# A change to a kernel

A Trainium2 kernel in raw Bass. Each change is traced through the code before it is run; then its result is given, and at the end why.

## The inputs

From the reference program:

~~~python
kernel_name = 'mk_seq_postln_d2_jaxref_r4_7ae0bc'
~~~

The reference program's inputs, by name, type and shape:

~~~text
L0_attn_x: float32 [2, 1024, 512]
L0_attn_cos: float32 [1024, 32]
L0_attn_sin: float32 [1024, 32]
L0_attn_Wq: float32 [512, 512]
L0_attn_Wk: float32 [512, 512]
L0_attn_Wv: float32 [512, 512]
L0_attn_Wo: float32 [512, 512]
L0_ffn_gate_up_packed: int32 [2816, 64]
L0_ffn_gate_up_scales: float16 [4, 2816]
L0_ffn_down_packed: int32 [512, 176]
L0_ffn_down_scales: float16 [11, 512]
L1_attn_Wq: float32 [32, 512]
L1_attn_Wk: float32 [32, 512]
L1_attn_Wog: float32 [512, 512]
L1_attn_Wig: float32 [512, 512]
L1_attn_Wo: float32 [512, 512]
L1_attn_g_norm_w: float32 [512]
L1_ffn_router_weight: float32 [512]
L1_ffn_router_bias: float32 [1]
L1_ffn_w1: float32 [512, 2048]
L1_ffn_b1: float32 [2048]
L1_ffn_w2: float32 [2048, 512]
L1_ffn_b2: float32 [512]
~~~

## The kernel

This version passes the check below. Parts that the changes do not touch are left out, as marked.

~~~python
from contextlib import ExitStack
import concourse.bass as bass
from concourse import mybir
F32 = mybir.dt.float32
F32R = mybir.dt.float32r
F16 = mybir.dt.float16
I32 = mybir.dt.int32
U16 = mybir.dt.uint16
ALU = mybir.AluOpType
ACT = mybir.ActivationFunctionType
AX = mybir.AxisListType
ds = bass.ds
P = 128
NB = 2
T = 1024
C = 512
KC = C // P
BLK = 512
TB = BLK // P
NBLK = NB * T // BLK
HEADS = 16
DH = C // HEADS
# ... lines 23 to 53 left out
class Constants:
    def __init__(self, nc, ctx):
        def sb(name, shape, dt=F32):
            return ctx.enter_context(nc.sbuf_tensor(name, shape, dt))
        self.ident = sb("ident", [P, P])
        self.ones = sb("ones", [P, P])
        self.before = sb("before", [P, P])
        self.head_mask = sb("head_mask", [P, P])
        self.upto = sb("upto", [P, P])
# ... lines 63 to 95 left out
class Carried:
    def __init__(self, nc, ctx):
        self.nc = nc
        size = 202 * 1024 + 64
        self.at = aligned(nc.sbuf_base)
        ctx.enter_context(nc.sbuf_tensor("arena", [P, size // 4], F32))
        self.ps = ctx.enter_context(nc.psum_tensor("ps", [P, 8, 512], F32))
        put = self.put
# ... lines 104 to 117 left out
    def put(self, name, shape, at, dt=F32):
        return self.nc.alloc_sbuf_tensor_at(name, shape, dt, offset=self.at + int(at * 1024))
def linear_attention(nc, x_in, xT, wT, gu_packed, gu_scales, dn_packed, dn_scales, dn_parts, carried, const):
    ctx, sems = ExitStack(), []
    ctx.callback(clear_semaphores, nc, sems)
    with ctx:
        def sb(name, shape, dt=F32):
            return ctx.enter_context(nc.sbuf_tensor(name, shape, dt))
        def sem(name):
            sems.append(nc.alloc_semaphore(name))
            return sems[-1]
        put = carried.put
# ... lines 130 to 170 left out
        ps = carried.ps
        KV, SMALL, PROJ, GROUP, ROWS_T = 0, 1, 4, 4, 0
# ... lines 173 to 188 left out
        s_xtl = sem("a_xt_lo_done")
# ... lines 190 to 227 left out
        s_qh = sem("a_q_hi_done")
        s_ql = sem("a_q_lo_done")
        s_y = sem("a_out_projected")
        s_r = sem("a_residual_added")
# ... lines 232 to 235 left out
        s_ft = sem("a_ffn_xt_transposed")
# ... lines 237 to 249 left out
        def _(sp):
# ... lines 251 to 267 left out
            def rows_of(n, tiles, s):
                first, last = TB * n + tiles[0], TB * n + tiles[-1] + 1
# ... lines 270 to 312 left out
        def _(act):
            def x_high(n):
# ... lines 315 to 317 left out
                cols = slice(2 * P, BLK) if n == 0 else slice(0, BLK)
# ... lines 319 to 433 left out
        def _(dve):
# ... lines 435 to 440 left out
            def x_low(n):
                dve.wait_ge(s_xth, n + 1)
                cols = slice(2 * P, BLK) if n == 0 else slice(0, BLK)
# ... lines 444 to 470 left out
            def kv_blocks(b):
                sums = ps[:, KV, 0:KC * (DH + 1)].rearrange("p (g e) -> p g e", g=KC)
                mask = const.head_mask[:, :].rearrange("p (h e) -> p h e", e=DH)
# ... lines 474 to 641 left out
        def _(pe):
# ... lines 643 to 646 left out
            def tile_kv(b, n, weights=(WK, WV)):
                i = NT * b + n
                h, t = n // TB, n % TB
                bank = PROJ + 2 * (n % 2)
# ... lines 651 to 805 left out
class FinishRows:
    def __init__(self, nc, x, y, junk, const, sb, sem):
        self.x, self.y, self.junk, self.const = x, y, junk, const
# ... lines 809 to 816 left out
        self.s_ye = sem("y_copied")
# ... lines 818 to 820 left out
        self.s_r = sem("fresidual_added")
# ... lines 822 to 848 left out
    def statistics(self, dve, b, t):
        dve.wait_ge(self.s_r, TB * b + t + 1)
# ... lines 851 to 854 left out
    def variance(self, dve, b):
# ... lines 856 to 860 left out
        dve.tensor_scalar(self.var[:, :], self.mv[:, :, 1], LN_EPS, None, ALU.add).then_inc(self.s_var, 1)
    def inverse_std(self, pool, b):
        pool.wait_ge(self.s_var, b + 1)
        pool.tensor_tensor(self.rstd[:, :], self.var[:, :], self.const.minus_half[:, :], ALU.pow).then_inc(self.s_rstd, 1)
# ... lines 865 to 871 left out
    def normalise(self, dve, b, t):
# ... lines 873 to 875 left out
        dve.tensor_scalar(x[:, t, :], x[:, t, :], self.mv[:, t, 0:1], self.rstd[:, t:t + 1], ALU.subtract,
                          ALU.mult).then_inc(self.s_out, 1)
HALF = 64
DK = 32
# ... lines 880 to 885 left out
def feed_forward_to_end(nc, carried, dn_packed, dn_parts, wqkT, wogT, wigT, woT, norm_w, router_w, router_b, x3, score,
# ... lines 887 to 889 left out
    with ctx:
        def sb(name, shape, dt=F32):
            return ctx.enter_context(nc.sbuf_tensor(name, shape, dt))
        def sem(name):
            sems.append(nc.alloc_semaphore(name))
            return sems[-1]
        WQK, WIG, WOG, WO = range(4)
        NW = 4
        REP = P // DK
        w_cols = [P, C, C, C]
        put = carried.put
# ... lines 901 to 906 left out
        acc = [[put(f"acc{part}_{i}", [P, BLK], 160 + 4 * part + 2 * i) for i in range(2)] for part in range(2)]
# ... lines 908 to 920 left out
        o_hi = put("o_hi", [P, KC, BLK], 132, F32R)
        o_lo = put("o_lo", [P, KC, BLK], 140, F32R)
        o_f = put("o_f", [P, KC, BLK], 160)
# ... lines 924 to 935 stand in the diff
        soft = put("soft", [P, TB, REP, DK], 194)
        decay = put("decay", [P, 4, TB, DK], 196)
        qx, qs, kx, ks = (put(name, [P, TB, DK], 198 + i / 2) for i, name in enumerate(("qx", "qs", "kx", "ks")))
        k_pair = put("k_pair", [P, TB, 2, DK], 200)
        q_pair = put("q_pair", [P, TB, 2, DK], 201)
# ... lines 941 to 972 left out
        scores = [put("scores0", [P, T], 152), put("scores1", [P, T], 104)]
# ... lines 974 to 985 left out
        row = [sb(f"row{b}", [P, NT8], I32) for b in range(NB)]
# ... lines 987 to 994 left out
        p_st = put("p_st", [P, 2, 6], 150 + 4 / 8)
        p_mv = [put(f"p_mv{i}", [P, 2, 2], 150 + (5 + i) / 8) for i in range(2)]
        p_var = [put(f"p_var{i}", [P, 2], 150 + (7 + i) / 8) for i in range(2)]
# ... lines 998 to 1004 stand in the diff
        LATE_Y = 1
        s_nw = sem("norm_w_loaded")
# ... lines 1007 to 1013 left out
        s_xtl = sem("bxt_lo_done")
# ... lines 1015 to 1026 left out
        s_sp = sem("softplus_done")
        s_sum = sem("gate_sums_done")
        s_dec = sem("decays_done")
# ... lines 1030 to 1043 stand in the diff
        s_ott = sem("o_transposed")
        s_oh = sem("o_hi_done")
        s_ol = sem("o_lo_done")
        s_of = sem("o_joined")
        s_go = sem("go_done")
        s_sg = sem("gsilu_done")
# ... lines 1050 to 1056 left out
        s_r = sem("gresidual_added")
# ... lines 1058 to 1129 left out
        rows = FinishRows(nc, x, y_sb, f_junk, const, sb, sem)
        block = ctx.enter_context(nc.Block())
        LAST = NBLK - 1
# ... lines 1133 to 1138 left out
            return NBLK if j == FRONT_X else None
        def unit(b, j, part):
            return 2 * (IT * b + j) + part
# ... lines 1142 to 1162 stand in the diff
        routed = score[:, TB:TB + NB * NT8]
        def raw(n):
            w = m_raw[n % SLOTS][:, :, :]
# ... lines 1166 to 1174 left out
        def _(sp):
# ... lines 1176 to 1189 left out
            sp.dma_start(w_raw[WQK][:, :, 0:2 * DK], wqkT).then_inc(s_w[WQK], 16)
            sp.dma_start(w_raw[WQK][:, :, 2 * DK:P], wqkT).then_inc(s_w[WQK], 16)
# ... lines 1192 to 1203 left out
            def chunk(n):
# ... lines 1205 to 1208 left out
                elif n == 2:
                    sp.wait_ge(s_su, TB * NBLK)
# ... lines 1211 to 1249 left out
        def _(act):
            def weight_high(i):
                act.wait_ge(s_w[i], 32 if i == WQK else 16)
                act.activation(w_hi[i][:, :, :], w_raw[i][:, :, :], ACT.Copy).then_inc(s_wh, 1)
            def x_high(k, c):
                act.wait_ge(s_tp, KC * (k - 1) + c + 1)
                act.activation(xt_hi[k % 2][:, c, :], ps[:, x_bank(k, c), :], ACT.Copy).then_inc(s_xth, 1)
# ... lines 1257 to 1262 left out
            def first_group(b, j, part):
# ... lines 1264 to 1269 left out
                act.activation(acc[part][u // 2 % 2][:, :], ps[:, FG, :], ACT.Copy, scale=gu_scale[:, part * IT + j, 0:1]).then_inc(s_g0, 1)
# ... lines 1271 to 1276 left out
            def f_high(k):
                act.wait_ge(s_h, k + 1)
                act.wait_ge(s_dn, max(0, k - HS + 1))
                act.activation(f_hi[k % HS][:, :], f_sg[k % 2][:, :], ACT.Copy).then_inc(s_hh, 1)
            def take_qk(n):
                act.wait_ge(s_qk, n + 1)
                act.wait_ge(s_sum, n)
                act.activation(qk_f[:, :], ps[:, qk_bank(n), :], ACT.Copy).then_inc(s_qkf, 1)
            def take_first_tokens():
                act.wait_ge(s_tok, 1)
                act.activation(first_tokens[:, :, :], ps[:, token_bank(0), :].rearrange("p (t f) -> p t f", t=TB)[:, :, 0:2 * DK],
                               ACT.Copy).then_inc(s_tkc, 1)
            def exponentials(n):
                act.wait_ge(s_qx, n + 1)
                act.activation(kx[:, :, :], tokens(n)[:, :, DK:2 * DK], ACT.Exp, scale=-1.0).then_inc(s_ke, 1)
                act.activation(qx[:, :, :], qx[:, :, :], ACT.Exp).then_inc(s_qe, 1)
            def softplus(n):
                act.wait_ge(s_ks, n + 1)
                act.activation(kx[:, :, :], ks[:, :, :], ACT.Exp).then_inc(s_k2, 1)
                act.wait_ge(s_k2, n + 1)
                act.wait_ge(s_tok, n + 1)
                act.activation(soft[:, :, :, :], kx[:, :, :].unsqueeze(2).to_broadcast([P, TB, REP, DK]), ACT.Ln, bias=1.0).then_inc(s_sp, 1)
            def decays(n):
                act.wait_ge(s_sum, n + 1)
                act.wait_ge(s_s, TB * n)
                act.activation(decay[:, :, :, :].rearrange("p a t d -> p (a t d)"), ps[:, qk_bank(n), :], ACT.Exp, scale=-1.0)
                act.activation(grow[:, :, :].rearrange("p t d -> p (t d)"), ps[:, qk_bank(n), 0:P], ACT.Exp)
                act.activation(dec[:, :], ps[:, token_bank(n), D_COL:D_COL + TB], ACT.Exp, scale=-1.0).then_inc(s_dec, 1)
            def take_pairs(n, t):
# ... lines 1306 to 1309 left out
                if i >= 2:
                    act.wait_ge(s_o, i - 1)
                act.activation(pair_t[t % 2][:, :, :].rearrange("d a n -> d (a n)"), ps[0:2 * DK, feature_bank(n, t), 0:2 * P], ACT.Copy).then_inc(s_pt, 1)
            def take_queries(n, t):
                i = TB * n + t
                act.wait_ge(s_ftt, i + 1)
                if n:
# ... lines 1317 to 1336 stand in the diff
                act.wait_ge(s_pl, KC * n)
                if i == 0:
                    act.wait_ge(rows.s_ss, TB * NBLK)
                if n >= 2:
                    act.wait_ge(s_rms, n - 1)
                act.activation(junk_a[:, :], o_tok[:, :], ACT.Square, accum_out=ss[n % 2][:, t:t + 1]).then_inc(s_ss, 1)
            def o_high(n, t):
# ... lines 1344 to 1347 left out
                act.activation(o_hi[:, :, t * P:(t + 1) * P], ps[:, OT, :].rearrange("p (m n) -> p m n", m=KC), ACT.Copy).then_inc(s_oh, 1)
            def silu(n, m):
# ... lines 1350 to 1354 left out
                elif m == 2:
                    act.wait_ge(s_o, TB * n + TB)
# ... lines 1357 to 1359 left out
                act.activation(sg[m][:, :], ps[:, gate_bank(n, m), :], ACT.Silu).then_inc(s_sg, 1)
            def fold_norm_w(chunks_of_c):
                act.wait_ge(s_nw, 16)
                act.wait_ge(s_w[WO], 16)
                for c in chunks_of_c:
                    act.activation(w_hi[WO][:, c, :], w_raw[WO][:, c, :], ACT.Copy, scale=nw[:, c:c + 1]).then_inc(s_fold, 1)
            def p_high(n, m):
                act.wait_ge(s_p, KC * n + m + 1)
                act.wait_ge(s_y, TB * n)
                act.activation(p_hi[:, m, :], sg[m][:, :], ACT.Copy).then_inc(s_ph, 1)
            def upper_half(n):
# ... lines 1371 to 1384 left out
                act.activation(m_hi[n][:, :, :], raw(n), ACT.Copy).then_inc(m_wh, 1)
# ... lines 1386 to 1389 left out
            def take_scores(b, bank):
                act.wait_ge(s_bc, b + 1)
                act.activation(scores[b][:, :].rearrange("p (a n) -> p a n", a=2), ps[:, bank:bank + 2, :], ACT.Copy).then_inc(s_sb, 1)
            def selected_high(b):
                for c in range(KC):
                    act.wait_ge(m_tp, KC * b + c + 1)
                    act.activation(mxt_hi[:, c, :], ps[:, H + c, :], ACT.Copy).then_inc(m_xth, 1)
            for b in range(NBLK):
                for j in range(IT):
# ... lines 1399 to 1420 left out
                    else:
                        act.activation(late_y[:, :], ps[:, LATE_Y, :], ACT.Copy).then_inc(s_ly, 1)
# ... lines 1423 to 1439 left out
            rows.take(act, LAST, 0, ps[:, FY, :], s_dn)
            for n in range(NBLK):
                for t in range(TB):
# ... lines 1443 to 1445 left out
                    if n == 0 and t == 0:
                        for u in range(1, TB):
                            rows.take(act, LAST, u, ps[:, FY + u, :], s_dn)
# ... lines 1449 to 1454 left out
                    elif n == 0 and t == 1:
                        rows.squares(act, LAST, range(2, TB))
                    elif n == 0 and t == 2:
# ... lines 1458 to 1464 stand in the diff
                        square_o(n, t - 1)
                    if n == 0 and t == 3:
                        take_qk(1)
# ... lines 1468 to 1487 left out
                silu(n, 1)
                if n < LAST:
                    decays(n + 1)
# ... lines 1491 to 1497 stand in the diff
                    take_pairs(n + 1, 0)
                p_high(n, 3)
            upper_half(2)
# ... lines 1501 to 1504 left out
            for b in range(NB):
                if b:
                    selected_high(b)
                for j in range(FT + 1):
                    if j < FT:
# ... lines 1510 to 1516 left out
                        act.activation(h_hi[j % HS][:, :], h[j % 2][:, :], ACT.Copy).then_inc(m_hh, 1)
                    if b == 0 and j == 2:
                        pair_weights(1)
                        take_scores(1, MY + 2)
# ... lines 1521 to 1526 left out
            for t in range(TB - 1):
# ... lines 1528 to 1530 left out
                act.activation(m_shift[:, t:t + 1], m_neg[:, t:t + 1], ACT.Copy, scale=m_rstd[:, t:t + 1]).then_inc(m_sf, 1)
# ... lines 1532 to 1535 left out
        def _(dve):
            def x_low(k, c):
                dve.wait_ge(s_xth, KC * (k - 1) + c + 1)
                dve.tensor_tensor(xt_lo[k % 2][:, c, :], ps[:, x_bank(k, c), :], xt_hi[k % 2][:, c, :].bitcast(F32), ALU.subtract).then_inc(s_xtl, 1)
# ... lines 1540 to 1545 left out
            def late_rows(u):
                r = x[LAST][:, TB - 1, :]
                if u == 12:
                    r = x[LAST][:, TB - 2, :]
                    dve.tensor_scalar(r, r, carried.last_mv[:, 0:1], carried.last_rstd[:, :], ALU.subtract, ALU.mult).then_inc(s_late, 1)
                elif u == 9:
                    dve.wait_ge(s_ly, 1)
                    dve.tensor_tensor(r, late_y[:, :], r, ALU.add).then_inc(s_late, 1)
# ... lines 1554 to 1556 left out
                elif u == 11:
# ... lines 1558 to 1561 left out
                    dve.tensor_scalar(carried.late_var[:, :], carried.late_mv[:, 1:2], LN_EPS, None, ALU.add).then_inc(s_late, 1)
                elif u == 15:
                    dve.wait_ge(s_lrstd, 1)
                    dve.tensor_scalar(r, r, carried.late_mv[:, 0:1], carried.late_rstd[:, :], ALU.subtract, ALU.mult).then_inc(s_late, 1)
# ... lines 1566 to 1570 left out
            def groups(b, j, part):
                u = unit(b, j, part)
                a = acc[part][u // 2 % 2]
                for c in range(1, KC):
# ... lines 1575 to 1579 left out
                    dve.scalar_tensor_tensor(out=a[:, :], in0=ps[:, FG + c, :], scalar=gu_scale[:, part * IT + j, c:c + 1],
                                             in1=a[:, :], op0=ALU.mult, op1=ALU.add).then_inc(s_acc, 1)
            def weight_low(i):
                dve.wait_ge(s_wh, i + 1)
                dve.tensor_tensor(w_lo[i][:, :, :], w_raw[i][:, :, :], w_hi[i][:, :, :].bitcast(F32), ALU.subtract).then_inc(s_wl, 1)
# ... lines 1585 to 1591 left out
            def q_shift(n):
# ... lines 1593 to 1596 left out
                dve.tensor_reduce(q_max[:, :], tokens(n)[:, :, 0:DK], AX.X, ALU.max).then_inc(s_qm, 1)
                dve.wait_ge(s_qm, n + 1)
                dve.tensor_tensor(qx[:, :, :], tokens(n)[:, :, 0:DK], q_max[:, :].unsqueeze(2).to_broadcast([P, TB, DK]),
                                  ALU.subtract).then_inc(s_qx, 1)
            def k_plus_one(n):
                dve.wait_ge(s_ke, n + 1)
                dve.tensor_scalar(kx[:, :, :], kx[:, :, :], 1.0, None, ALU.add).then_inc(s_k1, 1)
            def k_inverse(n):
                dve.wait_ge(s_k1, n + 1)
                dve.reciprocal(ks[:, :, :], kx[:, :, :]).then_inc(s_ks, 1)
# ... lines 1607 to 1609 left out
            def q_normalise(n):
                dve.wait_ge(s_qe, n + 1)
                dve.tensor_reduce(q_sum[:, :], qx[:, :, :], AX.X, ALU.add).then_inc(s_qn, 1)
# ... lines 1613 to 1615 left out
                dve.tensor_tensor(qs[:, :, :], qx[:, :, :], q_inv[:, :].unsqueeze(2).to_broadcast([P, TB, DK]), ALU.mult).then_inc(s_qn, 1)
# ... lines 1617 to 1620 left out
            def copies(v):
                return v.unsqueeze(2).to_broadcast([P, TB, REP, DK])
            def key_pairs(n):
                dve.wait_ge(s_dec, n + 1)
                dve.wait_ge(s_qn, 3 * n + 3)
                dve.wait_ge(s_su, TB * n)
                dve.tensor_tensor(k_pair[:, :, 0, :], ks[:, :, :], grow[:, :, :], ALU.mult)
                dve.tensor_tensor(k_pair[:, :, 1, :], ks[:, :, :], decay[:, 1, :, :], ALU.mult)
            def query_pairs(n):
                for a in range(2):
                    half = slice(a * HALF, (a + 1) * HALF)
                    dve.tensor_tensor(q_pair[half, :, a, :], qs[half, :, :], decay[half, 0, :, :], ALU.mult)
# ... lines 1633 to 1652 stand in the diff
                if i >= 2:
# ... lines 1654 to 1677 stand in the diff
                dve.tensor_tensor(o_lo[:, :, t * P:(t + 1) * P], ps[:, OT, :].rearrange("p (m n) -> p m n", m=KC),
                                  o_hi[:, :, t * P:(t + 1) * P].bitcast(F32), ALU.subtract).then_inc(s_ol, 1)
            def mean_square(n):
                dve.wait_ge(s_ss, TB * n + TB)
                dve.wait_ge(s_rms, n)
                dve.tensor_scalar(ms[:, :], ss[n % 2][:, :], 1.0 / C, GLA_EPS, ALU.mult, ALU.add).then_inc(s_ms, 1)
            def gated(n, m):
                k = KC * n + m
                dve.wait_ge(s_sg, k + 1)
                dve.wait_ge(s_of, TB * n + TB)
                dve.tensor_tensor(sg[m][:, :], sg[m][:, :], o_f[:, m, :], ALU.mult).then_inc(s_p, 1)
            def last_p_low(m):
                dve.wait_ge(s_ph, KC * LAST + m + 1)
                dve.tensor_tensor(p_lo[:, m, :], sg[m][:, :], p_hi[:, m, :].bitcast(F32), ALU.subtract).then_inc(s_pll, 1)
            def residual(n, t):
# ... lines 1693 to 1696 left out
                dve.scalar_tensor_tensor(out=x[n][:, t, :], in0=ps[:, y_bank(n, t), :], scalar=rms[n % 2][:, t:t + 1], in1=x[n][:, t, :],
                                         op0=ALU.mult, op1=ALU.add).then_inc(s_r, 1)
                dve.wait_ge(s_r, i + 1)
                dve.memset(filler[:, :], 0.0)
                dve.bn_stats(st[:, t, :], x[n][:, t, :]).then_inc(s_st, 1)
            def variance(n):
# ... lines 1703 to 1707 left out
                dve.tensor_scalar(var[:, :], mv[:, :, 1], LN_EPS, None, ALU.add).then_inc(s_var, 1)
            def normalise(n):
                dve.wait_ge(s_rstd, n + 1)
                for t in range(TB):
                    dve.tensor_scalar(x[n][:, t, :], x[n][:, t, :], mv[:, t, 0:1], rstd[:, t:t + 1], ALU.subtract,
                                      ALU.mult).then_inc(s_out, 1)
            def router(n):
                dve.wait_ge(s_out, TB * n + TB)
                dve.wait_ge(s_sc, n)
                if n == 0:
                    dve.wait_ge(s_rw, 32)
                    dve.wait_ge(rows.s_r, TB * NBLK)
                elif n == 2:
                    dve.wait_ge(s_cnt, 3 * NT8 - 1)
                for t in range(TB):
                    dve.wait_ge(s_dot, TB * n + t)
                    dve.tensor_tensor_reduce(out=router_junk[:, :], in0=x[n][:, t, :], in1=rw_sb[:, :], scale=1.0, scalar=0.0,
                                             op0=ALU.mult, op1=ALU.add, accum_out=dot[:, t:t + 1]).then_inc(s_dot, 1)
                dve.wait_ge(s_dot, TB * n + TB)
                dve.tensor_scalar(score[:, TB + TB * n:TB + TB * (n + 1)], dot[:, :], rb_sb[:, 0:1], None, ALU.add).then_inc(s_sc, 1)
            def lower_half(n):
                dve.wait_ge(m_wh, n + 1)
                dve.tensor_tensor(m_lo[n][:, :, :], raw(n), m_hi[n][:, :, :].bitcast(F32), ALU.subtract).then_inc(m_wl, 1)
            def diagonals(b):
# ... lines 1732 to 1738 left out
                dve.tensor_tensor(diag[b][:, :, :], const.ident[:, :].unsqueeze(1).to_broadcast([P, NT8, P]),
                                  routed[:, tiles].unsqueeze(2).to_broadcast([P, NT8, P]), ALU.mult).then_inc(s_diag, 1)
# ... lines 1741 to 1785 left out
            def selected_residual(b):
# ... lines 1787 to 1789 left out
                for t in range(TB):
                    dve.wait_ge(m_b2, 2 * TB * b + t + 1)
                    dve.scalar_tensor_tensor(out=xsel[b][:, t, :], in0=b2_sb[:, :], scalar=sel[b][:, t, 1:2], in1=xsel[b][:, t, :],
                                             op0=ALU.mult, op1=ALU.add).then_inc(m_b2, 1)
            def add_outputs(b):
                for t in range(TB):
                    dve.wait_ge(m_yt, TB * b + t + 1)
                    dve.wait_ge(m_b2, 2 * TB * b + TB + t + 1)
                    dve.scalar_tensor_tensor(out=xsel[b][:, t, :], in0=ps[:, MY + t, :], scalar=sel[b][:, t, 1:2], in1=xsel[b][:, t, :],
                                             op0=ALU.mult, op1=ALU.add).then_inc(m_r, 1)
# ... lines 1800 to 1802 left out
            def finish_selected(t):
# ... lines 1804 to 1806 left out
                dve.scalar_tensor_tensor(out=x_, in0=ps[:, MY + t, :], scalar=sel[1][:, t, 1:2], in1=x_, op0=ALU.mult, op1=ALU.add).then_inc(m_r, 1)
# ... lines 1808 to 1815 left out
                dve.tensor_scalar(m_var[:, t:t + 1], m_mv[:, t, 1:2], LN_EPS, None, ALU.add).then_inc(m_vr, 1)
                if t < TB - 1:
                    dve.tensor_scalar(m_neg[:, t:t + 1], m_mv[:, t, 0:1], -1.0, None, ALU.mult).then_inc(m_ng, 1)
            def normalise_selected(t):
                x_ = xsel[1][:, t, :]
                dve.wait_ge(m_rs, t + 2)
                dve.tensor_scalar(x_, x_, m_mv[:, t, 0:1], m_rstd[:, t:t + 1], ALU.subtract, ALU.mult).then_inc(m_out, 1)
            dve.memset(counts[:, 1, :], 0.0).then_inc(s_czero, 1)
            for b in range(NBLK):
                for j in range(IT):
# ... lines 1826 to 1847 left out
                    elif b < LAST:
                        if j == ROWS - 1:
                            rows.mean_square(dve, b - 1)
                        elif ROWS <= j < IT - 1:
                            rows.step(dve, b - 1, 2 * (j - ROWS) + 1)
                    elif j >= ROWS_LAST:
                        rows.step(dve, b - 1, 2 * (j - ROWS_LAST) + 1)
# ... lines 1855 to 1862 left out
                    elif b == LAST and j == FRONT_SUMS + 1:
                        key_copies(0)
                        rows.mean_square(dve, b - 1)
            weight_low(WIG)
            for c in range(KC):
# ... lines 1868 to 1879 stand in the diff
                    if n == 0 and t == 3:
                        weight_low(WOG)
                    if n == 1:
                        rows.add_residual(dve, LAST, t)
# ... lines 1884 to 1887 left out
                    if n == 0 and t == 1:
                        rows.mean_square(dve, LAST)
                    if n == LAST:
                        rank(0, 2 + t)
                if n == 1:
                    rows.variance(dve, LAST)
# ... lines 1894 to 1959 left out
            for b in range(NB):
                first, behind = ((0, PLAIN_0), (PLAIN_0, NPL))[b]
# ... lines 1962 to 1979 left out
        def _(pool):
# ... lines 1981 to 2109 left out
            for b in range(NB):
                for j in range(FT):
# ... lines 2112 to 2115 left out
                    pool.tensor_tensor(h_lo[j % HS][:, :], h[j % 2][:, :], h_hi[j % HS][:, :].bitcast(F32), ALU.subtract).then_inc(m_hl, 1)
# ... lines 2117 to 2125 left out
        def _(pe):
# ... lines 2127 to 2131 left out
            def project(b, j, part):
# ... lines 2133 to 2135 left out
                for c in range(KC):
                    if xn is not None:
                        pe.wait_ge(s_xtl, KC * (xn - 1) + c + 1)
# ... lines 2139 to 2147 left out
                    pe.matmul(ps[:, FG + c, :], gu_val[:, o, c, :], xt_hi[b % 2][:, c, :], start=True, stop=False)
                    pe.matmul(ps[:, FG + c, :], gu_val[:, o, c, :], xt_lo[b % 2][:, c, :], start=False, stop=True).then_inc(s_gu, 1)
            def down_tiles(k, tiles):
# ... lines 2151 to 2157 left out
                for t in tiles:
                    if k == 0 and t == LATE_Y:
                        pe.wait_ge(s_ly, 1)
                    if j == 0 and b:
                        pe.wait_ge(rows.s_ye, TB * (b - 1) + t + 1)
# ... lines 2163 to 2165 left out
                    ins.then_inc(s_dn, 1)
            def transpose_x(k, c):
                if k == NBLK + 1:
# ... lines 2169 to 2185 stand in the diff
                    bank_left(unit(LAST, FRONT_QK, 1), 0)
                for c in range(KC):
                    ins = three_products(pe, ps[:, qk_bank(n), :], w_hi[WQK][:, c, :], w_lo[WQK][:, c, :], xt_hi[n % 2][:, c, :], xt_lo[n % 2][:, c, :],
                                         c == 0, c == KC - 1)
# ... lines 2190 to 2196 stand in the diff
                    ins = pe.transpose(ps[:, token_bank(n), t * P:(t + 1) * P], qk_f[:, t * P:(t + 1) * P], const.ident[:, :])
                ins.then_inc(s_tok, 1)
            def gate_sums(n):
# ... lines 2200 to 2203 left out
                for a, m in enumerate((const.within, const.to_half, const.upto, const.before)):
                    pe.matmul(ps[:, qk_bank(n), a * P:(a + 1) * P], m[:, :], soft[:, :, 0, :], start=True, stop=True)
                for t in range(TB):
                    ins = pe.matmul(ps[:, token_bank(n), D_COL + t:D_COL + t + 1], soft[:, t, :, :].rearrange("p r d -> p (r d)"),
                                    const.ones[:, 0:1], start=True, stop=True)
                ins.then_inc(s_sum, 1)
            def transpose_features(n, t):
# ... lines 2211 to 2217 stand in the diff
                elif i == 1:
                    pe.wait_ge(rows.s_ye, TB * NBLK)
                F = feature_bank(n, t)
                pe.transpose(ps[0:2 * DK, F, 0:P], k_pair[:, t, :, :].rearrange("p a d -> p (a d)"), const.ident[:, :])
                pe.transpose(ps[0:2 * DK, F, P:2 * P], q_pair[:, t, :, :].rearrange("p a d -> p (a d)"), const.ident[:, :])
                pe.transpose(ps[:, F, 2 * P:3 * P], q_state[:, t, :, :].rearrange("p r d -> p (r d)"), const.ident[:, :]).then_inc(s_ftt, 1)
# ... lines 2224 to 2250 stand in the diff
                pe.wait_ge(s_ot, i + 1)
                pe.wait_ge(s_ol, i)
                for m in range(KC):
                    ins = pe.transpose(ps[:, OT, m * P:(m + 1) * P], o_tok[:, m * P:(m + 1) * P], const.ident[:, :])
                ins.then_inc(s_ott, 1)
            def gate_x(n, m, chunks_of_c=range(KC)):
                k = KC * n + m
                if n == 0:
                    if m == 0:
                        pe.wait_ge(s_wl, 2)
                    if m < 3:
# ... lines 2262 to 2275 stand in the diff
            def gate_o(n, m):
                if m == 0:
                    pe.wait_ge(s_ol, TB * n + TB)
# ... lines 2279 to 2295 left out
                if c == KC - 1:
                    ins.then_inc(s_y, 1)
            def out_bank_left(n, t):
# ... lines 2299 to 2307 stand in the diff
            def selected_transposes(b):
                pe.wait_ge(s_sel, 16 * TB * (b + 1))
                if b == 0:
                    pe.wait_ge(s_ol, TB * NBLK)
                    pe.wait_ge(s_ot, TB * NBLK)
                    pe.wait_ge(s_s, TB * NBLK)
                for c in range(KC):
                    if b:
                        pe.wait_ge(m_g, FT * b - KC + c + 1)
                    for t in range(TB):
                        ins = pe.transpose(ps[:, H + c, t * P:(t + 1) * P], xsel[b][:, t, c * P:(c + 1) * P], const.ident[:, :])
# ... lines 2319 to 2331 left out
            def down(b, j):
# ... lines 2333 to 2337 left out
                if b == 0 and j == 0:
                    pe.wait_ge(s_sb, NB)
                    pe.wait_ge(s_r, TB * NBLK)
# ... lines 2341 to 2356 left out
                if j == FT - 1:
                    ins.then_inc(m_yt, 1)
            def broadcast_scores(b, bank):
# ... lines 2360 to 2366 stand in the diff
                    ins = pe.matmul(ps[:, bank + a, :], const.ones[:, :], diag[b][:, 4 * a:4 * a + 4, :].rearrange("p a n -> p (a n)"),
                                    start=True, stop=True)
                ins.then_inc(s_bc, 1)
# ... lines 2370 to 2395 left out
            for c in range(KC):
                transpose_x(NBLK + 1, c)
            down_tiles(IT * NBLK - 1, range(TB))
# ... lines 2399 to 2408 stand in the diff
                        gate_x(0, t)
                    else:
                        project_qk(1)
# ... lines 2412 to 2430 left out
                if n < LAST:
                    gate_sums(n + 1)
                if n:
# ... lines 2434 to 2440 stand in the diff
            for t in range(2):
                out_bank_left(LAST, t)
                project_chunks(LAST, t, range(KC - 1))
# ... lines 2444 to 2450 left out
            broadcast_scores(1, MY + 2)
# ... lines 2452 to 2472 left out
def transformer_two_layers(nc, x, xT, wqT, wkT, wvT, woT, gu_packed, gu_scales, dn_packed, dn_scales,
# ... lines 2474 to 2481 left out
    with ExitStack() as ctx:
        const = Constants(nc, ctx)
        score = ctx.enter_context(nc.sbuf_tensor("score", [P, TB + NB * NT8], F32))
        carried = Carried(nc, ctx)
        linear_attention(nc, tiles(x), contracted(xT), [contracted(w) for w in (wkT, wvT, wqT, woT)],
                         gu_packed.rearrange("(k w) o -> w k o", w=P // NIB), gu_scales, dn_packed, dn_scales, dn_parts, carried, const)
# ... lines 2488 to 2528 left out
~~~

## The check

Each version is built for the chip and then run in the instruction-level simulator with its race detector on. The run must end, and the outputs must be finite and agree with the reference within bounds. A version can fail by a data race, a semaphore race, a deadlock, NaN or inf, wrong values, a read of memory that it has not written, or a refusal by the build. The simulator fills memory that was never written with NaN and refuses most reads of bytes that still belong to an earlier tile. The race detector takes semaphore waits and drains, with what follows from them, as order. Queue order serves between TensorE's matmuls and transposes, except in the row-tile case below; on another engine it does not order a compute instruction's write after an earlier compute instruction's read, whatever the distance. It also counts as data races, when nothing orders them, two engines on one PSUM bank and 32-partition quadrant, reads included; two matmuls from different row tiles of one tiling mode into one bank and quadrant; and two Pool instructions in which different Q7 cores both read or both write the same 16 partitions, the cores being counted from each operand's start partition. A wait on an engine's compute instruction covers its earlier compute instructions. Most reads of SBUF or PSUM bytes last written under another tensor's name are refused, padding included.

## Change 1, to the kernel above

~~~diff
--- before.py
+++ after.py
@@ -924,12 +924,11 @@
         p_hi = put("p_hi", [P, KC, BLK], 168, F32R)
         p_lo = put("p_lo", [P, KC, BLK], 176, F32R)
         q_state = put("q_state", [P, TB, REP, DK], 72)
-        k_end = put("k_end", [P, TB, REP, DK], 74)
+        k_end = put("k_end", [P, TB, DK], 74)
         pair_t = [put(f"pair_t{i}", [2 * DK, 2, P], 84 + i) for i in range(2)]
-        q_parts = [put(f"q_parts{i}", [P, P], 102 + i / 2, F32R) for i in range(2)]
+        q_rows = [put(f"q_rows{i}", [P, P], 102 + i / 2) for i in range(2)]
         at = [put(f"gat{i}", [P, P], 103 + i / 2) for i in range(2)]
-        state = [put(f"state{i}", [P, C], 104 + 2 * i) for i in range(2)]
-        s_parts = [put(f"s_parts{i}", [P, C], 148 + 2 * i, F32R) for i in range(2)]
+        state = [put(f"state{i}", [P, P], 104 + i / 2) for i in range(2)]
         o_tok = put("o_tok", [P, C], 184)
         qk_f = put("qk_f", [P, BLK], 194)
         first_tokens = put("first_tokens", [P, TB, 2 * DK], 192)
@@ -998,7 +997,7 @@
         p_rstd = [put(f"p_rstd{i}", [P, 2], 150 + (9 + i) / 8) for i in range(2)]
         m_filler = sb("mfiller", [P, 1])
         ps = carried.ps
-        G, Y, F, A, O, S, OT = 0, 2, 3, 4, 5, 6, 7
+        TOK, Y, F, AS, BC, OT = 3, 4, 5, 6, 6, 7
         D_COL = 128
         MY, H = 0, 4
         FY, FG = 0, 4
@@ -1030,14 +1029,12 @@
         s_ft = sem("features_ready")
         s_ftt = sem("features_transposed")
         s_pt = sem("pairs_taken")
-        s_qh = sem("q_parts_hi_done")
-        s_ql = sem("q_parts_lo_done")
+        s_qt = sem("queries_taken")
         s_a = sem("scores_done")
         s_at = sem("scores_masked")
         s_su = sem("state_update_done")
         s_s = sem("state_ready")
-        s_sh = sem("state_hi_done")
-        s_sl = sem("state_lo_done")
+        s_two = sem("two_chunks_done")
         s_o = sem("o_done")
         s_ot = sem("o_taken")
         s_ss = sem("o_squares_summed")
@@ -1142,21 +1139,21 @@
         def qk_bank(n):
             return F if n else FG
         def token_bank(n):
-            return A if n else FG + 1
+            return TOK if n else FG + 1
         def tokens(n):
             if n == 0:
                 return first_tokens[:, :, :]
             return ps[:, token_bank(n), :].rearrange("p (t f) -> p t f", t=TB)[:, :, 0:2 * DK]
         def gate_bank(n, m):
-            return {2: Y, 3: S}.get(m, G + m) if n == 0 else G + m % 2
+            return (0, 1, 2, AS)[m] if n == 0 else (Y, 0, Y, 1)[m]
+        def out_at(n, j):
+            return (3 + j % 2, slice((j // 2) * P, (j // 2 + 1) * P)) if n == 0 else (j, slice(0, P))
         def feature_bank(n, t):
             return OT if n == 0 and t == 0 else F
         def y_bank(n, t):
-            return (Y, F if n == LAST else G + 1)[t % 2]
+            return 2 + t % 2 if n == LAST else Y
         def x_bank(k, c):
-            if k <= NBLK + 1:
-                return FG + c
-            return G
+            return FG + c if k <= NBLK + 1 else F
         NPL = NB * NT8 // 2
         NPB = NPL // NB
         PLAIN_0 = 2
@@ -1317,20 +1314,18 @@
                     act.wait_ge(s_pl, KC * n - 1)
                 if i >= 2:
                     act.wait_ge(s_o, i - 1)
-                act.activation(q_parts[t % 2][:, :], ps[:, feature_bank(n, t), 2 * P:3 * P], ACT.Copy).then_inc(s_qh, 1)
-            def state_high(n, t):
-                i = TB * n + t
-                act.wait_ge(s_s, i + 1)
-                if i:
-                    act.wait_ge(s_o, i)
-                act.activation(s_parts[t % 2][:, :], state[t % 2][:, :], ACT.Copy).then_inc(s_sh, 1)
+                act.activation(q_rows[t % 2][:, :], ps[:, feature_bank(n, t), 2 * P:3 * P], ACT.Copy).then_inc(s_qt, 1)
             def take_o(n, t):
                 i = TB * n + t
                 act.wait_ge(s_o, i + 1)
                 act.wait_ge(s_ott, i)
                 act.wait_ge(s_ss, i)
                 act.wait_ge(s_pl, KC * n)
-                act.activation(o_tok[:, :], ps[:, O, :], ACT.Copy).then_inc(s_ot, 1)
+                if n == 0:
+                    chunks_out, chunks_in = "p (h a c) -> p a h c", ps[:, 3:5, 0:2 * P].rearrange("p a (h c) -> p a h c", c=P)
+                    act.activation(o_tok[:, :].rearrange(chunks_out, a=2, c=P), chunks_in, ACT.Copy).then_inc(s_ot, 1)
+                else:
+                    act.activation(o_tok[:, :].rearrange("p (j c) -> p j c", c=P), ps[:, 0:4, 0:P], ACT.Copy).then_inc(s_ot, 1)
             def square_o(n, t):
                 i = TB * n + t
                 act.wait_ge(s_ot, i + 1)
@@ -1458,7 +1453,6 @@
                         weight_high(WOG)
                     elif n == 0 and t == 3:
                         fold_norm_w(range(2))
-                    state_high(n, t)
                     if n == 0 and t == 0:
                         rows.squares(act, LAST, range(2))
                     if t:
@@ -1491,7 +1485,7 @@
                 p_high(n, 1)
                 silu(n, 2)
                 if n == 2:
-                    take_scores(0, O)
+                    take_scores(0, BC)
                 p_high(n, 2)
                 silu(n, 3)
                 if n < LAST:
@@ -1633,20 +1627,12 @@
             def query_copies(n):
                 dve.tensor_tensor(q_state[:, :, :, :], copies(qs[:, :, :]), copies(decay[:, 2, :, :]), ALU.mult)
             def key_copies(n):
-                dve.tensor_tensor(k_end[:, :, :, :], copies(ks[:, :, :]), copies(decay[:, 3, :, :]), ALU.mult).then_inc(s_ft, 1)
+                dve.tensor_tensor(k_end[:, :, :], ks[:, :, :], decay[:, 3, :, :], ALU.mult).then_inc(s_ft, 1)
             def features(n):
                 key_pairs(n)
                 query_pairs(n)
                 query_copies(n)
                 key_copies(n)
-            def q_low(n, t):
-                i = TB * n + t
-                dve.wait_ge(s_qh, i + 1)
-                q = q_parts[t % 2]
-                for a in (1, 3):
-                    part = slice(a * DK, (a + 1) * DK)
-                    ins = dve.tensor_tensor(q[part, :], ps[part, feature_bank(n, t), 2 * P:3 * P], q[part, :].bitcast(F32), ALU.subtract)
-                ins.then_inc(s_ql, 1)
             def mask(n, t):
                 i = TB * n + t
                 dve.wait_ge(s_a, i + 1)
@@ -1654,24 +1640,18 @@
                     dve.wait_ge(s_o, i - 1)
                 if n:
                     dve.wait_ge(s_pl, KC * n - 1)
-                dve.tensor_tensor(at[t % 2][:, :], ps[:, A, 0:P], const.upto[:, :], ALU.mult).then_inc(s_at, 1)
+                dve.tensor_tensor(at[t % 2][:, :], ps[:, AS, P:2 * P], const.upto[:, :], ALU.mult).then_inc(s_at, 1)
             def next_state(n, t):
                 i = TB * n + t
                 dve.wait_ge(s_su, i + 1)
-                if i >= 2:
-                    dve.wait_ge(s_sl, i - 1)
+                dve.wait_ge(s_a, i + 1)
+                dve.wait_ge(s_o, i)
                 if n % 2 == 0 and t == 0:
-                    dve.tensor_copy(state[t % 2][:, :], ps[:, S, :]).then_inc(s_s, 1)
+                    dve.tensor_copy(state[t % 2][:, :], ps[:, AS, 0:P]).then_inc(s_s, 1)
                 else:
                     dve.wait_ge(s_s, i)
                     dve.scalar_tensor_tensor(out=state[t % 2][:, :], in0=state[1 - t % 2][:, :], scalar=dec[:, t:t + 1],
-                                             in1=ps[:, S, :], op0=ALU.mult, op1=ALU.add).then_inc(s_s, 1)
-            def state_low(n, t):
-                i = TB * n + t
-                dve.wait_ge(s_sh, i + 1)
-                low = slice(P // 2, P)
-                dve.tensor_tensor(s_parts[t % 2][low, :], state[t % 2][low, :], s_parts[t % 2][low, :].bitcast(F32),
-                                  ALU.subtract).then_inc(s_sl, 1)
+                                             in1=ps[:, AS, 0:P], op0=ALU.mult, op1=ALU.add).then_inc(s_s, 1)
             def o_low(n, t):
                 i = TB * n + t
                 dve.wait_ge(s_oh, i + 1)
@@ -1868,12 +1848,10 @@
                 x_low(NBLK + 1, c)
             for n in range(NBLK):
                 for t in range(TB):
-                    q_low(n, t)
+                    mask(n, t)
                     next_state(n, t)
-                    mask(n, t)
                     if 0 < n < LAST:
                         x_low(NBLK + n + 1, t)
-                    state_low(n, t)
                     if n == 0 and t == 0:
                         for i in range(2 * (IT - ROWS_LAST), 3 * TB + 1):
                             rows.step(dve, LAST - 1, i)
@@ -2169,17 +2147,17 @@
                     bank_left(unit(NBLK, 0, 0), c)
                     pe.wait_ge(rows.s_out, TB * 2)
                 elif k > NBLK:
-                    if c:
-                        pe.wait_ge(s_xtl, KC * (k - 1) + c)
-                    else:
-                        pe.wait_ge(s_sg, KC * (k - NBLK - 1) - 1)
+                    i = TB * (k - NBLK - 1) + c
+                    pe.wait_ge(s_pt, i + 1)
+                    pe.wait_ge(s_qt, i + 1)
+                    if c == 0:
                         pe.wait_ge(rows.s_out, TB * (k - NBLK + 1))
                 for t in range(TB):
                     ins = pe.transpose(ps[:, x_bank(k, c), t * P:(t + 1) * P], x[k % NBLK][:, t, c * P:(c + 1) * P], const.ident[:, :])
                 ins.then_inc(s_tp, 1)
             def project_qk(n):
                 pe.wait_ge(s_xtl, KC * (NBLK + n))
-                pe.wait_ge(s_ql, TB * n)
+                pe.wait_ge(s_qt, TB * n)
                 pe.wait_ge(s_pt, TB * n)
                 if n == 0:
                     pe.wait_ge(s_wl, 1)
@@ -2190,7 +2168,7 @@
                 ins.then_inc(s_qk, 1)
             def transpose_qk(n):
                 pe.wait_ge(s_qkf, n + 1)
-                pe.wait_ge(s_at, TB * n)
+                pe.wait_ge(s_ot, TB * n)
                 if n == 0:
                     bank_left(unit(LAST, FRONT_TOK, 1), 1)
                 for t in range(TB):
@@ -2211,7 +2189,9 @@
                 i = TB * n + t
                 pe.wait_ge(s_ft, n + 1)
                 pe.wait_ge(s_pt, i)
-                pe.wait_ge(s_ql, i)
+                pe.wait_ge(s_qt, i)
+                if 0 < n < LAST:
+                    pe.wait_ge(s_xtl, KC * (NBLK + n) + t)
                 if i == 0:
                     pe.wait_ge(s_acc, 3 * unit(NBLK, 0, 0))
                     pe.wait_ge(s_xtl, KC * (NBLK + 1))
@@ -2224,27 +2204,46 @@
             def update(n, t):
                 i = TB * n + t
                 pe.wait_ge(s_s, i)
+                pe.wait_ge(s_at, i)
                 if n == 1 and t == 0:
                     pe.wait_ge(s_sg, KC)
                 if n == LAST and t == 0:
                     pe.wait_ge(s_sb, 1)
-                pe.matmul(ps[:, S, :], k_end[:, t, :, :].rearrange("p r d -> p (r d)"), x[n][:, t, :], start=True, stop=True).then_inc(s_su, 1)
+                for j in range(KC):
+                    ins = pe.matmul(ps[j * DK:(j + 1) * DK, AS, 0:P], k_end[:, t, :], x[n][:, t, j * P:(j + 1) * P],
+                                    start=True, stop=True, skip_group_check=True)
+                ins.then_inc(s_su, 1)
             def scores(n, t):
                 i = TB * n + t
                 pe.wait_ge(s_pt, i + 1)
                 pe.wait_ge(s_at, i)
                 pe.wait_ge(s_dec, n + 1)
-                pe.matmul(ps[:, A, 0:P], pair_t[t % 2][:, 0, :], pair_t[t % 2][:, 1, :], start=True, stop=True).then_inc(s_a, 1)
+                pe.matmul(ps[:, AS, P:2 * P], pair_t[t % 2][:, 0, :], pair_t[t % 2][:, 1, :], start=True, stop=True).then_inc(s_a, 1)
             def outputs(n, t):
                 i = TB * n + t
                 first = n % 2 == 0 and t == 0
                 pe.wait_ge(s_at, i + 1)
                 pe.wait_ge(s_ot, i)
-                ins = pe.matmul(ps[:, O, :], at[t % 2][:, :], x[n][:, t, :], start=True, stop=first)
                 if not first:
-                    pe.wait_ge(s_ql, i + 1)
-                    pe.wait_ge(s_sl, i)
-                    ins = pe.matmul(ps[:, O, :], q_parts[t % 2][:, :], s_parts[1 - t % 2][:, :], start=False, stop=True)
+                    pe.wait_ge(s_qt, i + 1)
+                    pe.wait_ge(s_s, i)
+                if i == 0:
+                    pe.wait_ge(rows.s_ye, TB * NBLK)
+                elif t == 0:
+                    pe.wait_ge(s_sg, KC * n)
+                for chunks_of_o in ((0, 1), (2, 3)) if n == 0 else (range(KC),):
+                    for j in chunks_of_o:
+                        bank, cols = out_at(n, j)
+                        ins = pe.matmul(ps[:, bank, cols], at[t % 2][:, :], x[n][:, t, j * P:(j + 1) * P], start=True, stop=first)
+                    if not first:
+                        if n == 0 and 2 in chunks_of_o:
+                            pe.wait_ge(s_two, t)
+                        for j in chunks_of_o:
+                            bank, cols = out_at(n, j)
+                            d = slice(j * DK, (j + 1) * DK)
+                            ins = pe.matmul(ps[:, bank, cols], q_rows[t % 2][d, :], state[1 - t % 2][d, :], start=False, stop=True)
+                        if n == 0 and 0 in chunks_of_o:
+                            ins.then_inc(s_two, 1)
                 ins.then_inc(s_o, 1)
             def transpose_o(n, t):
                 i = TB * n + t
@@ -2262,14 +2261,13 @@
                         pe.wait_ge(rows.s_ye, TB * LAST + m + 1)
                     else:
                         pe.wait_ge(s_s, TB)
-                elif m >= 2:
+                        pe.wait_ge(s_at, TB)
+                elif m == 0:
+                    pe.wait_ge(s_r, TB * n)
+                elif m == 2:
                     pe.wait_ge(s_sg, k - 1)
-                elif m == 1:
-                    pe.wait_ge(s_r, TB * n)
-                elif n < LAST:
-                    pe.wait_ge(s_xtl, KC * (NBLK + n + 1))
                 else:
-                    pe.wait_ge(s_sg, k - 1)
+                    pe.wait_ge(s_ot, TB * n + TB)
                 for c in chunks_of_c:
                     three_products(pe, ps[:, gate_bank(n, m), :], w_hi[WIG][:, c, m * P:(m + 1) * P], w_lo[WIG][:, c, m * P:(m + 1) * P],
                                    xt_hi[n % 2][:, c, :], xt_lo[n % 2][:, c, :], c == 0, False)
@@ -2299,9 +2297,11 @@
                 i = TB * n + t
                 if n == 0 and t == 0:
                     pe.wait_ge(s_wl, 4)
-                pe.wait_ge(s_r, max(i - 1, TB * n))
-                if t == 0:
-                    pe.wait_ge(s_ot, TB * n + TB)
+                pe.wait_ge(s_r, max(i - 1, TB * n) if n == LAST else i)
+                if t == 0 and n < LAST:
+                    pe.wait_ge(s_sg, KC * n + 3)
+                elif t == 0:
+                    pe.wait_ge(s_ot, TB * NBLK)
             def project_out(n, t):
                 out_bank_left(n, t)
                 project_chunks(n, t, range(KC))
@@ -2360,7 +2360,7 @@
                 pe.wait_ge(s_diag, b + 1)
                 if b == 0:
                     pe.wait_ge(s_ot, TB * LAST)
-                    pe.wait_ge(s_s, TB * LAST)
+                    pe.wait_ge(s_ol, TB * LAST)
                 else:
                     pe.wait_ge(s_r, TB * NBLK)
                 for a in range(2):
@@ -2399,10 +2399,10 @@
             for n in range(NBLK):
                 for t in range(TB):
                     transpose_features(n, t)
+                    update(n, t)
+                    scores(n, t)
                     if 0 < n < LAST:
                         transpose_x(NBLK + n + 1, t)
-                    update(n, t)
-                    scores(n, t)
                     if n:
                         project_out(n - 1, t)
                     elif t < 3:
@@ -2434,7 +2434,7 @@
                     gate_x(n, 2)
                 gate_o(n, 2)
                 if n == 2:
-                    broadcast_scores(0, O)
+                    broadcast_scores(0, BC)
                 if n:
                     gate_x(n, 3)
                 gate_o(n, 3)
~~~

### Trace

1. Hunks, in order.
- Buffers: `k_end` shrinks to [P,TB,DK]. `q_parts` becomes F32 `q_rows` at 102. `state` shrinks to [P,P] at 104 and 104.5. `s_parts` goes.
- Banks: TOK=3, Y=4, F=5, AS=BC=6, OT=7.
- Semaphores: `s_qt` and `s_two` are added; `s_qh`, `s_ql`, `s_sh`, `s_sl` go.
- Bank helpers: `token_bank`, `gate_bank`, `out_at`, `y_bank`, `x_bank` (F for k>5).
- ACT: `take_queries` writes `q_rows`; `state_high` goes; `take_o` reads banks 3-4 (n=0) or 0-3; `take_scores(0, BC)` reads banks 6-7.
- DVE: `key_copies` reshaped; `q_low` and `state_low` go; `mask` and `next_state` read AS, with `mask` first.
- PE: new waits in `transpose_x`, `project_qk`, `transpose_qk`, `transpose_features`, `gate_x`, `out_bank_left`, `broadcast_scores`. `update` uses column tiles, `outputs` uses row tiles, and `transpose_x` moves after `scores`.

Constants: NBLK=4, LAST=3, TB=KC=4, i=4n+t.

2. Shapes and values. `update` has lhsT [128,32], rhs [128,128] and output partitions 32j..32j+31, so quadrant j holds the state for channel chunk j. In `outputs`, `q_rows[d,:]` and `state[d,:]` both start at partition 32j, and `q_state` is replicated REP=4 times. `dec` is also replicated through `soft`. For n=0, `out_at` gives j=0 (3, 0:128), j=1 (4, 0:128), j=2 (3, 128:256), j=3 (4, 128:256). In "p (h a c)" the chunk is 2h+a, the bank 3+a and the columns h·128, which agrees. The Trainium skill, TensorE page, allows tile positions 0/32/64/96.

3. Written bits. In bank 3 the group for j=0 (start, then accumulate) finishes in program order before j=2's `start=True`. For n≥1 each chunk has its own bank. Every AS matmul is start and stop. No accumulation is broken.

4. Row tiles in one bank (n=0, t≥1). j=0 and j=2 share bank 3; j=1 and j=3 share bank 4. `s_two` increments on j=1's matmul, once for each t=1,2,3, and `pe.wait_ge(s_two, t)` precedes j=2. This wait covers the PE matmuls up to j=1's, so this pair is ordered. Across tiles, `pe.wait_ge(s_ot, i)` follows `s_o` of tile i-1. The increment `ins.then_inc(s_two, 1)` sits on j=1 and `s_o` on j=3, which are distinct instructions.

5. AS within a tile. PE writes `update(i)` then `scores(i)`. `mask(i)` waits `s_a ≥ i+1`, which covers both. `update(i+1)` waits `s_s ≥ i+1` and `s_at ≥ i+1`, so both DVE reads are done. `scores(i+1)` follows on the same queue. `gate_x(0,3)` into AS waits `s_s ≥ 4` and `s_at ≥ 4`, and `update(1,0)` waits `s_sg ≥ 4`. Closed.

6. State buffers. `next_state(i)` writes `state[t%2]`, which `outputs(i-1)` read; `dve.wait_ge(s_o, i)` orders that. DVE's own read in `next_state(i-1)` is covered by `s_s ≥ i`, or for the copy case through `s_su ≥ i+1`, since `update(i)` waited `s_s ≥ i`. Is there a cycle? `outputs(i-1)` needs `s_at ≥ i`, `s_s ≥ i-1` and `s_qt ≥ i`, all produced earlier. The position of the `outputs` call is left out; the passing `mask` order implies nothing against it.

7. Bank F=5 for `transpose_x`, k=n+5 with n=1,2. The index is i=4(k-5)+c=4n+t, and the waits `s_pt`, `s_qt ≥ i+1` free F after the features. `x_low(k,c)` raises `s_xtl` to 4(k-1)+c+1=4(4+n)+t+1. `transpose_features(n,t+1)` waits exactly that count. After t=3, `project_qk(n+1)` waits 4(4+n+1), which is that count. For n=0, F=5=FG+1 is `token_bank(0)` and `x_bank(5,1)`. `transpose_features(0,1)` follows the i=0 wait `s_xtl ≥ 20`, and `s_ft ≥ 1` follows `s_dec`, which covers ACT's reads. Closed.

8. n=0 outputs in banks 3 and 4. Bank 3 is FY+3, freed by `rows.s_ye ≥ 16`. Bank 4 is FG, `x_bank(5,0)` and `qk_bank(0)`, freed by `s_xtl ≥ 20`, `s_acc` and `s_dec`. `transpose_qk(1)` into bank 3 waits `s_ot ≥ 4`. `project_out(0,0)` into bank 4 waits `s_sg ≥ 3`. `take_o(0,3)` precedes `o_low`, and `gate_o(0,0)` waits `s_ol ≥ 4`, so bank 4 is free.

9. Bank 3 as TOK and as output bank for n≥1. `outputs(n,0)` waits `s_at ≥ i+1`. `mask` follows `s_a`, which follows `scores`, which waited `s_dec ≥ n+1`, and that covers ACT's `exponentials` and `decays`. DVE's `q_shift` reads precede `s_qx`. PE writes to `D_COL` of TOK come from `gate_sums`, whose waits are left out, though `s_sp` follows the token reads.

10. Bank Y=4 for n≥1. `project_out(n-1,t)` waits `s_r ≥ i`. `gate_x(n,0)` waits `s_r ≥ 4n`; m=2 waits `s_sg ≥ 4n+1`; `project_out(n,0)` waits `s_sg ≥ 4n+3`. Gate banks 0 and 1 wait `s_ot ≥ 4n+4`, and `outputs(n+1,0)` waits `s_sg ≥ 4(n+1)`. For LAST, banks 2 and 3 wait `s_ot ≥ 16` and `s_r ≥ max(i-1,12)`. All readers are covered.

11. `broadcast_scores(0, BC)` writes banks 6 and 7 at n=2, after `gate_o(2,2)`.
- Bank 7: `s_ol ≥ 12` covers `o_low(2,3)` and, through `s_oh`, `o_high(2,3)`.
- Bank 6: the wait `s_s ≥ 12` is removed. Is `next_state(2,3)`'s read still ordered? DVE runs `next_state(2,3)` in the t-loop. `o_low(2,3)` needs `s_oh ≥ 12`, hence `outputs(2,3)` and `mask(2,3)`, so it lies after `mask(2,3)`. `next_state` directly follows `mask` on the queue. `s_ol ≥ 12` therefore covers it.
- Afterwards `update(3,0)` waits `s_sb ≥ 1` before writing bank 6.
- Does bank 7's next writer, `transpose_o(3,0)`, wait for `take_scores`? It follows `update(3,0)` on PE, because it needs `outputs(3,0)`, hence `s_a ≥ 13`. That wait holds it.
- The earlier bank pair was O=5 and S=6, so the `s_sb` wait was sized for the same event.

12. Bank 7 before n=0. `transpose_features(0,0)` writes OT, read by `take_pairs` and `take_queries`. `outputs(0,0)` is `first` and skips `s_qt`. `transpose_o(0,0)` waits `s_ot ≥ 1`; `transpose_features(0,1)` waits `s_qt ≥ 1`. The ACT order is left out, but `take_pairs(0,0)` and `take_queries(0,0)` head the tile, and `take_o(0,0)` comes later.

13. Removed waits. `q_low` gave PE an order on F, now given by `s_qt`. `state_high` gave ACT `s_s ≥ i+1`; `decays(n+1)` still waits `s_s ≥ 4(n+1)` before rewriting `dec`. `state` at 104 is later reused by `scores1`; it still starts at the same offset and is smaller. ACT's read of `f_junk` or `scores0` at 152 no longer overlaps `s_parts`. `take_queries` keeps `s_o ≥ i-1` for `q_rows`. Whether any left-out ACT write leaned on `state_high`'s waits cannot be seen.

14. Group check. The Trainium skill does not say what the group check does with two groups in bank 3 or with fp32 row and column tiles. `update` passes `skip_group_check`, and the groups in `outputs` never interleave within one bank.

15. Weighing. No printed pair is unordered, and no wait cycle appears. The riskiest new accesses are the row-tiled writes of j=2 and j=3 into banks 3 and 4, closed by `pe.wait_ge(s_two, t)`, and the broadcast into bank 6, closed by `pe.wait_ge(s_ol, TB * LAST)`. The remaining risk is a race in left-out lines. The forecast is a pass.

Verdict before the run: it passes the check (chance of passing: 62 in 100).

### Result

The version passed the check.

## Why change 1 passed

A near version failed with a data race:

~~~text
PsumBankConflict: PSUM bank conflict (core 0): PE WRITE(ps) and the earlier PE WRITE(ps) both use PSUM bank 3, partitions 0-31, and nothing orders them: the earlier instruction is PE instruction #2600 and engine PE is only synchronized with PE instructions through #2581. PSUM collision: two Tensor Engine matmuls from different row tiles (stationary operands at SBUF partitions 0 and 64, tiling mode 32x128) write the same PSUM bank quadrant (partitions 0-127 and 0-127) without ordering. The PE array runs different row tiles of one tiling mode concurrently; on trn2 this is NRT error 1004 (PSUM_COLLISION) at 4 or more fp32 columns per matmul and silently wrong sums at 1-2 columns.
[cut]
~~~

From that version to this one:

~~~diff
--- before.py
+++ after.py
@@ -1035,4 +1035,5 @@
         s_su = sem("state_update_done")
         s_s = sem("state_ready")
+        s_two = sem("two_chunks_done")
         s_o = sem("o_done")
         s_ot = sem("o_taken")
@@ -2236,8 +2237,12 @@
                         ins = pe.matmul(ps[:, bank, cols], at[t % 2][:, :], x[n][:, t, j * P:(j + 1) * P], start=True, stop=first)
                     if not first:
+                        if n == 0 and 2 in chunks_of_o:
+                            pe.wait_ge(s_two, t)
                         for j in chunks_of_o:
                             bank, cols = out_at(n, j)
                             d = slice(j * DK, (j + 1) * DK)
                             ins = pe.matmul(ps[:, bank, cols], q_rows[t % 2][d, :], state[1 - t % 2][d, :], start=False, stop=True)
+                        if n == 0 and 0 in chunks_of_o:
+                            ins.then_inc(s_two, 1)
                 ins.then_inc(s_o, 1)
             def transpose_o(n, t):
~~~

The tightest spot is `outputs` for n == 0, where four chunks share two banks. `out_at(0, j)` sends j=0 and j=2 to bank 3, and j=1 and j=3 to bank 4. The state matmuls take `q_rows[t % 2][d, :]` from partition 32j, so j=0 and j=2 are different row tiles.

The near version's message fits this pair: bank 3, "stationary operands at SBUF partitions 0 and 64, tiling mode 32x128". It prints no source lines, so #2600 is likely j=0 of tile t=1, the first tile that is not `first`.

The rule comes from the check and the message: queue order serves between TensorE's matmuls and transposes, except between two matmuls from different row tiles of one tiling mode into one bank and quadrant. The Trainium skill, PSUM page, agrees that software must synchronize row tiles that share a bank.

`ins.then_inc(s_two, 1)` sits on j=1's matmul, once each for t=1, 2, 3. `pe.wait_ge(s_two, t)` holds back the state matmuls of chunks 2 and 3 until the count reaches t. A wait on an engine's compute instruction covers its earlier compute instructions, so it also covers j=0, and the bank 4 pair j=1 and j=3 is ordered by the same wait. For n≥1, `(j, slice(0, P))` gives each row tile its own bank. The kernel before the change had no such pair, since one matmul read all of `q_parts`. A chip run of either version: not run.

The trace in hindsight. Step 4 decided it, by the right cause.

Step 3 is false in "Every AS matmul is start and stop": `gate_bank(0, 3)` is AS, and `gate_x` passes `c == 0, False`, so that group accumulates. It does no harm, since the waits of step 5 keep `update` and `scores` out of the bank meanwhile.

Step 6 holds, but for two trips, in "`state[t%2]`, which `outputs(i-1)` read". `outputs(i-1)` reads `state[1 - (t-1) % 2]`, which is `state[t%2]`, so that read is real, except at i=1 and i=9, where `outputs(i-1)` is `first` and reads no state; the wait still suffices.

Step 10 is false in "`project_out(n-1,t)` waits `s_r ≥ i`" under the trace's i=4n+t: the call computes its own i from n-1, so the count is 4(n-1)+t.

Step 13 is loose in "it still starts at the same offset": only `state0` stays at 104; `state1` moved from 106 to 104.5. It is false in "no longer overlaps `s_parts`": the old `s_parts` filled 148 to 152 and `scores0` starts at 152, so those two never overlapped, and the place of `f_junk` is not printed.

Steps 6, 8, 9, 11, 12 and 13 rested on left-out call order or waits. The pass settles, for the simulator only, those doubts and step 14's doubt about the group check.

To carry over. When a change splits a matmul into row tiles (operands sliced at partitions 32j), list the PSUM bank of each tile's output. Any two different row tiles of one tiling mode that share a bank and quadrant need a semaphore wait, with a count that matches on every trip, or an explicit drain between them.
